# A change to a kernel

A Trainium2 kernel in raw Bass. Each change is traced through the code before it is run; then its result is given, and at the end why.

## The inputs

From the reference program:

~~~python
kernel_name = 'mk_flamingo_gated_d2_seqx_r4_61b352'
~~~

The reference program's inputs, by name, type and shape:

~~~text
x: float32 [4, 512, 512]
ctx_1024: float32 [4, 512, 256]
g_xattn: float32 [2]
g_ffn: float32 [2]
L0_xattn_Wq: float32 [128, 256]
L0_xattn_bq: float32 [128]
L0_xattn_Wk: float32 [128, 256]
L0_xattn_bk: float32 [128]
L0_ffn_pweight: float32 [512, 512, 4]
L0_ffn_nweight: float32 [512, 512, 4]
L0_ffn_exps: float32 [4]
L0_ffn_bexps: float32 [4]
L0_ffn_mask_weight: float32 [4]
L0_ffn_scale: float32 [1]
L0_ffn_pbias: float32 [512, 4]
L0_ffn_nbias: float32 [512, 4]
L0_ffn_biasscale: float32 [1]
L1_xattn_Wq: float32 [512, 2048]
L1_xattn_Wk: float32 [256, 2048]
L1_xattn_Wv: float32 [256, 2048]
L1_xattn_Wo: float32 [2048, 512]
L1_xattn_gq: float32 [128]
L1_xattn_gk: float32 [128]
L1_ffn_topk_idx: int32 [2, 256, 4]
L1_ffn_topk_weight: float32 [2, 256, 4]
L1_ffn_gate_weight: float32 [16, 352, 512]
L1_ffn_up_weight: float32 [16, 352, 512]
L1_ffn_down_weight: float32 [16, 512, 352]
~~~

## The kernel

This version passes the check below. Parts that the changes do not touch are left out, as marked.

~~~python
from contextlib import ExitStack
import concourse.bass as bass
from concourse import mybir
F32 = mybir.dt.float32
F32R = mybir.dt.float32r
I32 = mybir.dt.int32
ALU = mybir.AluOpType
ACT = mybir.ActivationFunctionType
AX_X = mybir.AxisListType.X
P = 128
B, S, D, C = 4, 512, 512, 256
NT = S // P
DT = D // P
CT = C // P
H, HD = 16, 128
NBITS = 4
E, I, TOPK = 16, 352, 4
IT = -(-I // P)
IW = [min(P, I - P * j) for j in range(IT)]
EPS = 1e-5
ROUND = 1.5 * 2.0 ** 23
BQ, BK, GQ, GK = range(4)
# ... lines 23 to 32 stand in the diff
    for key in L0_ORDER:
        if key[0] in kinds:
            found[key] = n
            n += 4
    return found, n
TURN, TURNS = numbered("ADFP")
XN, XNS = numbered("adf")
# ... lines 40 to 45 stand in the diff
    with ExitStack() as ctx:
        def sb(name, shape, dt=F32):
            return ctx.enter_context(nc.sbuf_tensor(name, shape, dt))
        def sem(name):
            return ctx.enter_context(nc.semaphore(name))
        def hi_lo(name, shape):
            return [sb(f"{name}_{part}", shape, F32R) for part in ("hi", "lo")]
        def f32(ap):
            return ap.bitcast(F32)
        x_sb = sb("x_sb", [P, B, NT, D])
        xnT = hi_lo("xnT", [P, B, DT, S])
        cT = hi_lo("cT", [P, B, CT, S])
        probT = hi_lo("probT", [P, NT, S])
        kv = hi_lo("kv", [P, 2, 2, S])
        qT = hi_lo("qT", [P, 2, S])
        oT = hi_lo("oT", [P, S])
        wq = hi_lo("wq", [P, DT * HD])
        wkv = hi_lo("wkv", [P, CT, 2 * HD])
        wo = hi_lo("wo", [P, D])
        prob = sb("prob", [P, NT, S])
# ... lines 66 to 76 stand in the diff
        small = sb("small", [P, 16])
        bit_w = sb("bit_w", [P, NBITS])
        gain = sb("gain", [P, 1])
        stats = sb("stats", [P, 4, 6])
        mean_var = sb("mean_var", [P, B, NT, 2])
        var_eps = sb("var_eps", [P, NT])
        rstd = sb("rstd", [P, B, NT])
        neg_max = sb("neg_max", [P, 2, NT])
        neg_bias = sb("neg_bias", [P, 2, NT])
        row_sum = sb("row_sum", [P, 2, NT])
        inv_sum = sb("inv_sum", [P, 2, NT])
        q_ss = sb("q_ss", [P, 2, NT])
        q_scale = sb("q_scale", [P, 2, NT])
        k_ss = sb("k_ss", [P, NT])
        k_ms = sb("k_ms", [P, NT])
        k_rs = sb("k_rs", [P, NT])
        idx = sb("idx", [P, NT, TOPK], I32)
        idx_f = sb("idx_f", [P, NT, TOPK])
# ... lines 95 to 103 stand in the diff
        w_bank = [ctx.enter_context(nc.psum_tensor(f"w_bank{i}", [P, 512], F32)) for i in range(2)]
# ... lines 105 to 118 stand in the diff
            sem("moments"), sem("var_ready"), sem("rstd_ready"), sem("xn_ready"), sem("turned"), sem("turned_hi"), sem("turned_lo"))
        qk0_mm, qk0_hi, qk0_lo, e0_mm, e0_max, e0_exp, e0_inv, e0_scaled = (
            sem("qk0_mm"), sem("qk0_hi"), sem("qk0_lo"), sem("e0_mm"), sem("e0_max"), sem("e0_exp"), sem("e0_inv"),
            sem("e0_scaled"))
        wide_mm, wide_added, bias_added = sem("wide_mm"), sem("wide_added"), sem("bias_added")
        wq_hi, wq_lo, wkv_hi, wkv_lo, wo_hi, wo_lo = (
            sem("wq_hi"), sem("wq_lo"), sem("wkv_hi"), sem("wkv_lo"), sem("wo_hi"), sem("wo_lo"))
# ... lines 126 to 133 stand in the diff
        pv_mm, o_hi, o_lo, w_mm, w_added = sem("pv_mm"), sem("o_hi"), sem("o_lo"), sem("w_mm"), sem("w_added")
        gu_hi, gu_lo, dn_hi, dn_lo = sem("gu_hi"), sem("gu_lo"), sem("dn_hi"), sem("dn_lo")
        g_mm, u_mm, silu_ready, h_ready, h_hi, h_lo, d_mm, y_added = (
            sem("g_mm"), sem("u_mm"), sem("silu_ready"), sem("h_ready"), sem("h_hi"), sem("h_lo"), sem("d_mm"),
            sem("y_added"))
# ... lines 139 to 142 left out
        def need(eng, s, per, h, k, c):
            wait(eng, s, h * (B * per) + (per * k + c))
# ... lines 145 to 149 left out
        c_area = [t[:, :, :, :].rearrange("p b j s -> p (b j s)") for t in cT]
        gu_w = [[w_area[part][:, slot * GU:(slot + 1) * GU] for part in range(2)] for slot in range(2)]
        dn_w = [[c_area[part][:, slot * DN:(slot + 1) * DN] for part in range(2)] for slot in range(2)]
        x_area = x_sb[:, 1:B, :, :].rearrange("p b i d -> p (b i d)")
        gu_stage, dn_stage = x_area[:, 0:GU], x_area[:, GU:GU + DN]
        hT = [[t[:, 0:IT, :] for t in probT],
              [t[:, :, :, :].rearrange("p a b s -> p (a b) s")[:, 0:IT, :] for t in kv]]
        def cols(area, which, dj, j):
            at = (which * DT + dj) * I + j * P
            return area[:, at:at + IW[j]]
# ... lines 160 to 188 stand in the diff
                    src = w1[n, h] if isinstance(h, int) else w1[n, bass.ds(h, 1), :, :].rearrange("a p s -> p (a s)")
                    sp.dma_start(stage[:, n, :], src).then_inc(arrived, 16)
            sp.wait_ge(bit_added, NBIT_CHUNKS)
            head_weights(0)
            with sp.Fori(1, H) as h:
                head_weights(h)
            for b in range(1, B):
                sp.wait_ge(w_added, 4 * (B * (H - 1) + b + 1))
                sp.dma_start(out_tiles[b], x_sb[:, b, :, :]).then_inc(stored, 16)
            sp.wait_ge(stored, 16 * (B - 1))
            def expert_weights(e):
                for area, w, arrived, used in ((gu_stage, w_gu, gu_in, gu_lo), (dn_stage, w_dn, dn_in, dn_lo)):
                    wait(sp, used, e)
                    src = w[e] if isinstance(e, int) else w[bass.ds(e, 1), :, :].rearrange("a p s -> p (a s)")
                    sp.dma_start(area, src).then_inc(arrived, 16)
# ... lines 204 to 206 left out
            for t in range(NT):
                sp.wait_ge(y_added, NT * (E - 1) + t + 1)
                sp.dma_start(out_tiles[0][:, t, :], x_sb[:, 0, t, :]).then_inc(stored, 16)
            sp.wait_ge(stored, 16 * (B - 1 + NT))
        @block.tensor
        def _(pe):
# ... lines 213 to 217 left out
            def turn(n, tile, ready, count):
                pe.wait_ge(ready, count)
                wait(pe, turned_lo, n - 1)
                for j in range(4):
                    last = pe.transpose(t_bank[n % 2][:, j * P:(j + 1) * P], tile[:, j * P:(j + 1) * P], ident[:])
                last.then_inc(turned, 1)
            pe.wait_ge(ident_ready, 2)
            for kind, b in L0_ORDER:
                if kind in "ADF":
                    for i in range(NT):
                        turn(TURN[kind, b] + i, xn[:, i, :], xn_ready, XN[kind.lower(), b] + i + 1)
                elif kind == "P":
# ... lines 230 to 236 stand in the diff
                            at = (n * CT + cj) * P
                            last = product(j_bank[n][:], [t[:, at:at + P] for t in w0s],
                                           [t[:, b, cj, :] for t in cT], cj == 0, cj == CT - 1)
                        last.then_inc(qk0_mm, 1)
                elif kind == "S":
# ... lines 242 to 246 left out
                elif kind in "CE":
# ... lines 248 to 250 left out
                    for i in range(NT):
# ... lines 252 to 254 left out
                        for j in range(DT):
                            last = product(w_bank[n % 2][:], [t[:, b, j, i * P:(i + 1) * P] for t in xnT],
                                           [t[:, j, :] for t in right], j == 0, j == DT - 1)
                        last.then_inc(wide_mm, 1)
            def step(h, k, proj=True, score=True, value=True):
                def scores(i):
# ... lines 261 to 263 left out
                    if i == 0:
                        need(pe, q_lo, 1, h, u, 1)
                        need(pe, kT_lo, 1, h, u, 1)
                    need(pe, p_exp, 4, h, u, i - 1)
                    product(s_bank[i % 2][:], [t[:, u % 2, i * P:(i + 1) * P] for t in qT],
                            [t[:, u % 2, 0, :] for t in kv]).then_inc(s_mm, 1)
                def probs(i):
                    if not score:
# ... lines 272 to 285 stand in the diff
                    if not value:
                        return
                    w = k - 2
                    need(pe, p_lo, 4, h, w, 4)
                    need(pe, v_lo, 1, h, w, 1)
                    need(pe, kv_copied, 2, h, k - 1, 2 if proj else 0)
                    for j in range(NT):
                        last = product(j_bank[0][:], [t[:, w % 2, 1, j * P:(j + 1) * P] for t in kv],
                                       [t[:, j, :] for t in probT], j == 0, j == NT - 1)
                    last.then_inc(pv_mm, 1)
                def project_out(i):
# ... lines 297 to 299 left out
                    if i == 0:
                        need(pe, o_lo, 1, h, w, 1)
                        wait(pe, wo_lo, h + (1 if k >= 2 else 0))
                    need(pe, w_added, 4, h, w, i - 1)
                    product(w_bank[i % 2][:], [t[:, i * P:(i + 1) * P] for t in oT],
                            [t[:] for t in wo]).then_inc(w_mm, 1)
                def key_value(half):
                    if not proj:
                        return
# ... lines 309 to 315 stand in the diff
                            need(pe, o_lo, 1, h, k - 2, 1)
                    for a in range(2):
                        t0 = (2 * half + a) * P
                        for cj in range(CT):
                            last = product(j_bank[1 - half][:, a * 2 * HD:(a + 1) * 2 * HD],
                                           [t[:, k, cj, t0:t0 + P] for t in cT],
                                           [t[:, cj, :] for t in wkv], cj == 0, cj == CT - 1)
                    last.then_inc(kv_mm, 1)
                def query():
                    if not proj:
                        return
                    wait(pe, wq_lo, h + 1)
# ... lines 328 to 330 left out
                    for dj in range(DT):
                        last = product(j_bank[1][:], [t[:, dj * HD:(dj + 1) * HD] for t in wq],
                                       [t[:, k, dj, :] for t in xnT], dj == 0, dj == DT - 1)
                    last.then_inc(q_mm, 1)
                def key_turn():
                    if not proj:
                        return
                    need(pe, k_scaled, 1, h, k, 1)
                    if score:
                        need(pe, p_lo, 4, h, k - 1, 2)
# ... lines 341 to 364 stand in the diff
                project_out(1)
                scores(3)
                query()
# ... lines 368 to 374 stand in the diff
            step(0, 0, score=False, value=False)
            step(0, 1, value=False)
            step(0, 2)
            step(0, 3)
            with pe.Fori(1, H) as h:
                for k in range(B):
                    step(h, k)
            step(H, 0, proj=False)
            step(H, 1, proj=False, score=False)
            for i in range(NT):
                turn(TURNS + i, xn[:, i, :], xn_ready, XNS + i + 1)
            def expert_step(it, k, up=True, down=True):
                def gate_up(j):
# ... lines 388 to 393 left out
                    for dj in range(DT):
                        last = product(s_bank[bank][0:IW[j], :], [cols(a, 0, dj, j) for a in gu_w[k % 2]],
                                       [t[:, 0, dj, :] for t in xnT], dj == 0, dj == DT - 1)
                    last.then_inc(g_mm, 1)
                    need_e(pe, h_ready, IT, it, k, j - 1)
                    for dj in range(DT):
                        last = product(t_bank[bank][0:IW[j], :], [cols(a, 1, dj, j) for a in gu_w[k % 2]],
                                       [t[:, 0, dj, :] for t in xnT], dj == 0, dj == DT - 1)
                    last.then_inc(u_mm, 1)
                def project_down(t):
# ... lines 404 to 411 left out
                    for j in range(IT):
                        last = product(w_bank[t % 2][:], [a[0:IW[j], j, t * P:(t + 1) * P] for a in hT[e % 2]],
                                       [a[0:IW[j], j * D:(j + 1) * D] for a in dn_w[e % 2]], j == 0, j == IT - 1)
                    last.then_inc(d_mm, 1)
# ... lines 416 to 430 left out
        def _(act):
            def copy_hi(dst, src):
                return nc.scalar.copy(dst, src)
            def turned_tile(kind, b, i, n):
                act.wait_ge(turned, n + 1)
                dst = probT[0][:, :, i * P:(i + 1) * P] if kind == "P" else xnT[0][:, b, :, i * P:(i + 1) * P]
                copy_hi(dst, t_bank[n % 2][:].rearrange("p (j q) -> p j q", j=4)).then_inc(turned_hi, 1)
            act.wait_ge(vec_in, 16)
            nc.scalar.activation(tanh_g[:], vec[:, G_X:G_X + 4], ACT.Tanh).then_inc(gates_tanh, 1)
            nc.scalar.activation(small[:, 0:NBITS], vec[:, MASK:MASK + NBITS], ACT.Tanh, scale=0.5).then_inc(
# ... lines 441 to 452 stand in the diff
                elif kind == "Q":
                    for n, bias in enumerate((BQ, BK)):
                        act.wait_ge(qk0_mm, 2 * b + n + 1)
                        wait(act, e0_mm, 4 * b)
                        nc.scalar.activation(qT[0][:, n, :], j_bank[n][:], ACT.Identity,
                                             bias=vec[:, bias:bias + 1]).then_inc(qk0_hi, 1)
                elif kind == "S":
                    def scaled(i):
                        act.wait_ge(e0_inv, PROB[kind, b] + i + 1)
                        nc.scalar.mul(prob[:, i, :], prob[:, i, :], inv_sum[:, b % 2, i:i + 1]).then_inc(e0_scaled, 1)
                    for i in range(NT):
# ... lines 464 to 467 left out
                        nc.scalar.activation(prob[:, i, :], s_bank[i % 2][:], ACT.Exp, bias=neg_max[:, b % 2, i:i + 1],
                                             accum_out=row_sum[:, b % 2, i:i + 1]).then_inc(e0_exp, 1)
                        if i:
                            scaled(i - 1)
                    scaled(NT - 1)
                elif kind == "P":
# ... lines 474 to 482 stand in the diff
                        if b % NBITS == NBITS - 1:
                            act.wait_ge(bit_added, b + 1)
                            copy_hi(wf[0][:, b // NBITS, :], bit_acc).then_inc(wf_hi, 1)
            def step(h, k, proj=True, score=True, value=True):
                def softmax(i):
                    if not score:
# ... lines 489 to 492 left out
                    nc.scalar.activation(prob[:, i, :], s_bank[i % 2][:], ACT.Exp,
                                         bias=neg_bias[:, u % 2, i:i + 1], scale=q_scale[:, u % 2, i:i + 1],
                                         accum_out=row_sum[:, u % 2, i:i + 1]).then_inc(p_exp, 1)
                def probs_hi(i):
                    if not score:
# ... lines 498 to 504 stand in the diff
                    need(act, kv_mm, 2, h, k, half + 1)
                    if half == 0:
                        need(act, kT_mm, 1, h, k - 1, 1)
                        need(act, v_lo, 1, h, k - 1, 1)
                    nc.scalar.copy(kv_raw[:, 2 * half:2 * half + 2, :],
                                   j_bank[1 - half][:].rearrange("p (a c) -> p a c", a=2)).then_inc(kv_copied, 1)
                if k == 0 and proj:
                    wait(act, wkv_in, h * 16 + 16)
                    need(act, kv_mm, 2, h, -1, 2)
                    copy_hi(wkv[0][:, :, :].rearrange("p a c -> p (a c)"), stage[:, 0, :]).then_inc(wkv_hi, 1)
                if k == 2:
                    wait(act, wo_in, h * 16 + 16)
                    need(act, w_mm, 4, h, -1, 4)
                    copy_hi(wo[0][:], stage[:, 2, :]).then_inc(wo_hi, 1)
                softmax(0)
                if k == 0 and proj:
                    wait(act, wq_in, h * 16 + 16)
                    need(act, q_mm, 1, h, -1, 1)
                    copy_hi(wq[0][:], stage[:, 1, :]).then_inc(wq_hi, 1)
                softmax(1)
                if value:
                    need(act, pv_mm, 1, h, k - 2, 1)
                    need(act, w_mm, 4, h, k - 3, 4)
                    copy_hi(oT[0][:], j_bank[0][:]).then_inc(o_hi, 1)
# ... lines 529 to 531 left out
                if proj:
                    need(act, kv_copied, 2, h, k, 2)
                    need(act, k_scaled, 1, h, k - 1, 1)
                    for i in range(NT):
                        nc.scalar.activation(ksq[:, i, :], kv_raw[:, i, 0:HD], ACT.Square, scale=HD ** -0.5,
                                             accum_out=k_ss[:, i:i + 1]).then_inc(k_squares, 1)
                probs_hi(1)
                softmax(2)
                softmax(3)
                if proj:
                    need(act, q_mm, 1, h, k, 1)
# ... lines 543 to 554 stand in the diff
            step(0, 0, score=False, value=False)
            step(0, 1, value=False)
            step(0, 2)
            step(0, 3)
            with act.Fori(1, H) as h:
                for k in range(B):
                    step(h, k)
            step(H, 0, proj=False)
            step(H, 1, proj=False, score=False)
            for i in range(NT):
                turned_tile("M", 0, i, TURNS + i)
            def gate_up_hi(it, k):
                need_e(act, gu_in, 16, it, k, 16)
                need_e(act, u_mm, IT, it, k - 2, IT)
                copy_hi(gu_w[k % 2][0], gu_stage).then_inc(gu_hi, 1)
            def expert_step(it, k, more=True):
                def silu(j):
# ... lines 572 to 574 left out
                    nc.scalar.activation(prob[0:IW[j], g, :], s_bank[g][0:IW[j], :], ACT.Silu).then_inc(silu_ready, 1)
                def inner_hi(j):
# ... lines 577 to 579 left out
                    copy_hi(hT[k % 2][0][0:IW[j], j, :],
                            prob[0:IW[j], 2 + (IT * k + j) % 2, :]).then_inc(h_hi, 1)
# ... lines 582 to 584 left out
                copy_hi(dn_w[k % 2][0], dn_stage).then_inc(dn_hi, 1)
# ... lines 586 to 592 left out
            act.wait_ge(q_mm, B * H)
            act.wait_ge(kv_mm, 2 * B * H)
# ... lines 595 to 603 left out
        def _(dve):
# ... lines 605 to 609 left out
            def lower(dst, src, hi):
                return nc.vector.tensor_tensor(dst, src, hi, ALU.subtract)
            def tile_moments(b, i):
# ... lines 613 to 615 left out
                then_wait(nc.vector.bn_stats(stats[:, n % 4, :], x_sb[:, b, i, :]))
                nc.vector.bn_aggr(mean_var[:, b, i, :], stats[:, n % 4, :]).then_inc(moments, 1)
            def turned_tile(kind, b, i, n):
                dve.wait_ge(turned_hi, n + 1)
                where = [t[:, :, i * P:(i + 1) * P] if kind == "P" else t[:, b, :, i * P:(i + 1) * P]
# ... lines 621 to 627 stand in the diff
            nc.vector.tensor_tensor(gain[:], vec[:, GQ:GQ + 1], vec[:, GK:GK + 1], ALU.mult).then_inc(gain_ready, 1)
            dve.wait_ge(gates_tanh, 1)
            dve.wait_ge(mask_tanh, 1)
            then_wait(nc.vector.tensor_scalar(small[:, 4:8], small[:, 0:4], 0.5, 0.5, ALU.mult, ALU.add))
# ... lines 632 to 643 left out
            for kind, b in L0_ORDER:
# ... lines 645 to 647 left out
                elif kind == "m":
                    dve.wait_ge(x_in[b], 16)
# ... lines 650 to 655 left out
                elif kind == "Q":
                    for n, bias in enumerate((BQ, BK)):
                        dve.wait_ge(qk0_hi, 2 * b + n + 1)
                        nc.vector.scalar_tensor_tensor(
                            out=qT[1][:, n, :], in0=j_bank[n][:], scalar=vec[:, bias:bias + 1],
                            in1=f32(qT[0][:, n, :]), op0=ALU.add, op1=ALU.subtract).then_inc(qk0_lo, 1)
# ... lines 662 to 676 left out
                elif kind in "CE":
                    for i in range(NT):
                        n = WIDE[kind, b] + i
                        dve.wait_ge(wide_mm, n + 1)
                        here = x_sb[:, b, i, :]
                        if kind == "C":
                            nc.vector.scalar_tensor_tensor(
                                out=here, in0=w_bank[n % 2][:], scalar=tanh_g[:, 0:1], in1=here,
                                op0=ALU.mult, op1=ALU.add).then_inc(wide_added, 1)
                        else:
                            dve.wait_ge(bias_added, NT * b + i + 1)
                            nc.vector.tensor_tensor(here, w_bank[n % 2][:], here, ALU.add).then_inc(wide_added, 1)
                        dve.wait_ge(wide_added, n + 1)
# ... lines 690 to 696 stand in the diff
                        wait(dve, wf_lo, j)
                        nc.vector.tensor_scalar(bit_acc, stage[:, at, :], factor, None, ALU.mult).then_inc(
                            bit_added, 1)
                    else:
                        nc.vector.scalar_tensor_tensor(out=bit_acc, in0=stage[:, at, :], scalar=factor, in1=bit_acc,
                                                       op0=ALU.mult, op1=ALU.add).then_inc(bit_added, 1)
                    dve.wait_ge(bit_added, b + 1)
                    if b == NBIT_CHUNKS - 1:
                        steps = float(2 ** NBITS - 1)
                        then_wait(nc.vector.tensor_scalar(bias_t, bit_acc, -1.0, 1.0, ALU.max, ALU.min))
                        then_wait(nc.vector.tensor_scalar(bias_t, bias_t, steps, None, ALU.mult))
                        then_wait(nc.vector.tensor_scalar(bias_t, bias_t, ROUND, None, ALU.add))
                        then_wait(nc.vector.tensor_scalar(bias_t, bias_t, -ROUND, 1.0 / steps, ALU.add, ALU.mult))
                        nc.vector.tensor_scalar(bias_t, bias_t, vec[:, BSCALE:BSCALE + 1], tanh_g[:, 2:3],
                                                ALU.mult, ALU.mult).then_inc(bias_ready, 1)
            dve.wait_ge(idx_in, 32)
            then_wait(nc.vector.tensor_copy(idx_f[:], idx[:]))
            for e in range(E):
                then_wait(nc.vector.scalar_tensor_tensor(
                    out=picked[:], in0=idx_f[:], scalar=float(e), in1=topw[:], op0=ALU.is_equal, op1=ALU.mult))
                then_wait(nc.vector.tensor_reduce(share[:, :, e:e + 1], picked[:], AX_X, ALU.add))
            then_wait(nc.vector.tensor_scalar(share[:], share[:], tanh_g[:, 3:4], None, ALU.mult))
            own_max, own_inv = sem("own_max"), sem("own_inv")
            def step(h, k, proj=True, score=True, value=True):
                def maximum(i):
                    if not score:
                        return
                    u = k - 1
# ... lines 725 to 730 stand in the diff
                    nc.vector.tensor_tensor(neg_bias[:, u % 2, i:i + 1], neg_max[:, u % 2, i:i + 1],
                                            q_scale[:, u % 2, i:i + 1], ALU.mult).then_inc(s_max, 1)
                def probs_lo(i):
                    if not score:
# ... lines 735 to 741 stand in the diff
                    w = k - 2
                    need(dve, w_mm, 4, h, w, i + 1)
                    if i == 0:
                        need(dve, own_inv, 2, h, w, 2)
                    here = x_sb[:, w % B, i, :]
                    nc.vector.scalar_tensor_tensor(out=here, in0=w_bank[i % 2][:], scalar=inv_sum[:, w % 2, i:i + 1],
# ... lines 748 to 753 stand in the diff
                    need(dve, own_inv, 2, h, w, 1)
                    nc.vector.tensor_scalar(inv_sum[:, w % 2, :], inv_sum[:, w % 2, :], tanh_g[:, 1:2], None,
                                            ALU.mult).then_inc(own_inv, 1)
                    need(dve, o_hi, 1, h, w, 1)
                    lower(oT[1][:], j_bank[0][:], f32(oT[0][:])).then_inc(o_lo, 1)
                if proj:
                    need(dve, kv_copied, 2, h, k, 2)
                    need(dve, pv_mm, 1, h, k - 2, 1)
                    nc.vector.tensor_copy(kv[0][:, k % 2, 1, :].rearrange("p (j c) -> p j c", j=NT),
                                          kv_raw[:, :, HD:2 * HD]).then_inc(v_hi, 1)
# ... lines 764 to 786 stand in the diff
            step(0, 0, score=False, value=False)
            step(0, 1, value=False)
            step(0, 2)
            step(0, 3)
            with dve.Fori(1, H) as h:
                for k in range(B):
                    step(h, k)
# ... lines 794 to 799 stand in the diff
            for i in range(NT):
                turned_tile("M", 0, i, TURNS + i)
            def expert_step(it, k, up=True, down=True):
# ... lines 803 to 811 left out
                def add(t):
# ... lines 813 to 816 left out
                    here = x_sb[:, 0, t, :]
                    at = it * 2 + e
                    factor = share[:, t, at:at + 1] if isinstance(at, int) else share[:, t, bass.ds(at, 1)]
                    nc.vector.scalar_tensor_tensor(out=here, in0=w_bank[t % 2][:], scalar=factor, in1=here,
                                                   op0=ALU.mult, op1=ALU.add).then_inc(y_added, 1)
# ... lines 822 to 835 left out
        def _(pool):
# ... lines 837 to 841 left out
            def lower(dst, src, hi):
                return nc.gpsimd.tensor_tensor(dst, src, hi, ALU.subtract)
            def inverse_deviations(n, b):
                pool.wait_ge(moments, NT * (n + 1))
                wait(pool, rstd_ready, n)
                nc.gpsimd.tensor_tensor(var_eps[:], mean_var[:, b, :, 1], eps[:], ALU.add).then_inc(var_ready, 1)
                pool.wait_ge(var_ready, n + 1)
                nc.gpsimd.tensor_tensor(rstd[:, b, :], var_eps[:], minus_half[:], ALU.pow).then_inc(
                    rstd_ready, 1)
            nc.gpsimd.memset(ident[:], 0.0).then_inc(ident_ready, 1)
            pool.wait_ge(ident_ready, 1)
            nc.gpsimd.affine_select(out=ident[:], in_=ident[:], compare_op=ALU.not_equal, fill=1.0, base=0,
                                    pattern=[[-1, P]], channel_multiplier=1).then_inc(ident_ready, 1)
# ... lines 855 to 867 stand in the diff
                    pool.wait_ge(bias_ready, 1)
                    pool.wait_ge(xn_ready, XN["d", b] + NT)
                    for i in range(NT):
# ... lines 871 to 898 stand in the diff
                nc.gpsimd.tensor_tensor(k_rs[:], k_ms[:], minus_half[:], ALU.pow).then_inc(k_own, 1)
                need(pool, k_own, 2, h, k, 2)
                keys = kv_raw[:, :, 0:HD]
                nc.gpsimd.tensor_tensor(keys, keys, k_rs[:].unsqueeze(2).to_broadcast([P, NT, HD]),
                                        ALU.mult).then_inc(k_scaled, 1)
# ... lines 904 to 918 stand in the diff
            def expert_step(it, k, more=True):
                def inner_lo(j):
                    need_e(pool, h_hi, IT, it, k, j + 1)
                    lower(hT[k % 2][1][0:IW[j], j, :], prob[0:IW[j], 2 + (IT * k + j) % 2, :],
                          f32(hT[k % 2][0][0:IW[j], j, :])).then_inc(h_lo, 1)
                need_e(pool, dn_hi, 1, it, k, 1)
                lower(dn_w[k % 2][1], dn_stage, f32(dn_w[k % 2][0])).then_inc(dn_lo, 1)
# ... lines 926 to 938 left out
def kernel(**inputs):
# ... lines 940 to 945 left out
    ctxT = a["ctx_1024"].transpose(0, 2, 1).reshape(B, CT, P, S)
# ... lines 947 to 951 left out
    w0 = np.stack([a[n].T.reshape(CT, P, P).transpose(1, 0, 2) for n in ("L0_xattn_Wq", "L0_xattn_Wk")], axis=1)
    planes = np.stack([a[n].transpose(2, 1, 0).reshape(NBITS, DT, P, D) for n in ("L0_ffn_pweight", "L0_ffn_nweight")],
# ... lines 954 to 956 left out
    bits = np.concatenate([planes.reshape(DT * NBITS, 2, P, D), bias], axis=0)
    wk, wv = (a[n].reshape(CT, P, H, HD).transpose(2, 1, 0, 3) for n in ("L1_xattn_Wk", "L1_xattn_Wv"))
    wkv = np.stack([wk, wv], axis=3).reshape(H, P, CT * 2 * HD)
    wq = a["L1_xattn_Wq"].reshape(DT, P, H, HD).transpose(2, 1, 0, 3).reshape(H, P, DT * HD)
# ... lines 961 to 971 left out
        "topk_w": by_tile(a["L1_ffn_topk_weight"]),
# ... lines 973 to 981 left out
~~~

## The check

Each version is built for the chip and then run in the instruction-level simulator with its race detector on. The run must end, and the outputs must be finite and agree with the reference within bounds. A version can fail by a data race, a semaphore race, a deadlock, NaN or inf, wrong values, a read of memory that it has not written, or a refusal by the build. The simulator fills memory that was never written with NaN and refuses most reads of bytes that still belong to an earlier tile.

## Change 1, to the kernel above

~~~diff
--- before.py
+++ after.py
@@ -23,10 +23,9 @@
 G_X, G_F, EXPS, BEXPS, MASK, SCALE, BSCALE = 4, 6, 8, 12, 16, 20, 21
 NVEC = 22
 L0_ORDER = [(word[0], int(word[1:])) for word in """
-    K0 K1 m0 a0 A0 Q0 K2 m1 a1 A1 S0 K3 K4 G0 G1 P0 G2 G3 C0 Q1 S1 G4 G5 G6 d0 D0 P1 m2 G7 a2 A2 G8 G9 C1 G10 G11 G12
-    Q2 S2 G13 G14 G15 d1 D1 P2 m3 G16 G17 a3 A3 G18 G19 C2 B0 B1 Q3 S3 E0 d2 D2 P3 E1 f0 F0 C3 B2 f1 F1 d3 D3 E2 B3
-    f2 F2 E3 f3 F3""".split()]
-NSPLIT = 1 + B
+    K0 K1 Q0 K2 S0 m0 a0 A0 K3 K4 P0 m1 G0 G1 C0 G2 Q1 S1 G3 a1 A1 P1 G4 G5 d0 D0 G6 m2 C1 G7 G8 G9 Q2 S2 G10 a2 A2
+    P2 G11 G12 d1 D1 G13 m3 C2 G14 G15 G16 G17 G18 G19 B0 B1 E0 Q3 S3 a3 A3 E1 f0 F0 d2 D2 P3 B2 C3 E2 f1 F1 d3 D3
+    B3 f2 F2 E3 f3 F3""".split()]
 NBIT_CHUNKS = (DT + 1) * NBITS
 def numbered(kinds):
     found, n = {}, 0
@@ -40,6 +39,7 @@
 MOMENTS, NMOMENTS = numbered("mCE")
 WIDE, WIDES = numbered("CE")
 PROB, PROBS = numbered("S")
+P_BANK = (1, 0, 1, 1)
 def flamingo_kernel(nc, x, ctxT, vecs, w0, bits, w1, w_gu, w_dn, topk_idx, topk_w, out):
     x_tiles = x.rearrange("(b i p) d -> b p i d", b=B, p=P)
     out_tiles = out.rearrange("(b i p) d -> b p i d", b=B, p=P)
@@ -66,11 +66,10 @@
         xn = sb("xn", [P, NT, D])
         stage = sb("stage", [P, 4, S])
         kv_raw = sb("kv_raw", [P, NT, 2 * HD])
-        sq = sb("sq", [P, S])
-        ksq = sb("ksq", [P, NT, HD])
+        sqs = hi_lo("sqs", [P, S])
         ident = sb("ident", [P, P])
         vec = sb("vec", [P, NVEC])
-        ones = sb("ones", [P, 1])
+        ones = sb("ones", [P, 2], F32R)
         minus_half = sb("minus_half", [P, NT])
         eps = sb("eps", [P, NT])
         tanh_g = sb("tanh_g", [P, 4])
@@ -95,9 +94,12 @@
         topw = sb("topw", [P, NT, TOPK])
         picked = sb("picked", [P, NT, TOPK])
         share = sb("share", [P, NT, E])
+        sq = xn[:, 0, :]
+        ksq = xn[:, 1, :].rearrange("p (i c) -> p i c", i=NT)
         bias_t = kv_raw[:, 0:2, :].rearrange("p a c -> p (a c)")
         bit_acc = kv_raw[:, 2:4, :].rearrange("p a c -> p (a c)")
         w0s = oT
+        split_stage = [bias_t, stage[:, 0:2, :], stage[:, 2:4, :], x_sb[:, B - 1, 0:2, :], x_sb[:, B - 1, 2:4, :]]
         wf = [t[:, :, :, :].rearrange("p a b c -> p (a b) c") for t in kv]
         s_bank = [ctx.enter_context(nc.psum_tensor(f"s_bank{i}", [P, 512], F32)) for i in range(2)]
         t_bank = [ctx.enter_context(nc.psum_tensor(f"t_bank{i}", [P, 512], F32)) for i in range(2)]
@@ -105,14 +107,15 @@
         j_bank = [ctx.enter_context(nc.psum_tensor(f"j_bank{i}", [P, 512], F32)) for i in range(2)]
         vec_in, idx_in = sem("vec_in"), sem("idx_in")
         x_in = [sem(f"x_in{b}") for b in range(B)]
-        chunk_in = [sem(f"chunk_in{i}") for i in range(2)]
+        split_in = [sem(f"split_in{i}") for i in range(1 + B)]
+        planes_in = [sem(f"planes_in{i}") for i in range(2)]
         wq_in, wkv_in, wo_in = sem("wq_in"), sem("wkv_in"), sem("wo_in")
         gu_in, dn_in, stored = sem("gu_in"), sem("dn_in"), sem("stored")
         ident_ready, const_ready, gain_ready = sem("ident_ready"), sem("const_ready"), sem("gain_ready")
         gates_tanh, mask_tanh, bit_w_ready, share_ready = (
             sem("gates_tanh"), sem("mask_tanh"), sem("bit_w_ready"), sem("share_ready"))
         dve_own, pool_own = sem("dve_own"), sem("pool_own")
-        chunk_hi, chunk_lo = sem("chunk_hi"), sem("chunk_lo")
+        split_hi, split_lo = sem("split_hi"), sem("split_lo")
         bit_tanh, bit_diff, bit_added = sem("bit_tanh"), sem("bit_diff"), sem("bit_added")
         wf_hi, wf_lo, bias_ready = sem("wf_hi"), sem("wf_lo"), sem("bias_ready")
         moments, var_ready, rstd_ready, xn_ready, turned, turned_hi, turned_lo = (
@@ -126,8 +129,8 @@
         kv_mm, kv_copied, k_squares, k_scaled, v_hi, v_lo = (
             sem("kv_mm"), sem("kv_copied"), sem("k_squares"), sem("k_scaled"), sem("v_hi"), sem("v_lo"))
         kT_mm, kT_hi, kT_lo = sem("kT_mm"), sem("kT_hi"), sem("kT_lo")
-        q_mm, q_hi, q_lo, q_squared, q_ss_mm, q_ss_out, q_scale_ready = (
-            sem("q_mm"), sem("q_hi"), sem("q_lo"), sem("q_squared"), sem("q_ss_mm"), sem("q_ss_out"),
+        q_mm, q_hi, q_lo, q_squared, sq_lo, q_ss_mm, q_ss_out, q_scale_ready = (
+            sem("q_mm"), sem("q_hi"), sem("q_lo"), sem("q_squared"), sem("sq_lo"), sem("q_ss_mm"), sem("q_ss_out"),
             sem("q_scale_ready"))
         s_mm, s_max, p_exp, p_turned, p_hi, p_lo = (
             sem("s_mm"), sem("s_max"), sem("p_exp"), sem("p_turned"), sem("p_hi"), sem("p_lo"))
@@ -160,29 +163,34 @@
         block = ctx.enter_context(nc.Block())
         @block.sync
         def _(sp):
-            sp.dma_start(x_sb[:, 0, :, :], x_tiles[0]).then_inc(x_in[0], 16)
+            def context(b):
+                sp.dma_start(split_stage[1 + b], ctxT[b].rearrange("j p s -> p j s")).then_inc(split_in[1 + b], 16)
+            def rows(b):
+                sp.dma_start(x_sb[:, b, :, :], x_tiles[b]).then_inc(x_in[b], 16)
+            def planes(g):
+                if g < 2:
+                    sp.wait_ge(split_lo, 2 + g)
+                else:
+                    sp.wait_ge(bit_added, g - 1)
+                at = 2 * (g % 2)
+                sp.dma_start(stage[:, at:at + 2, :], bits[g].rearrange("w p s -> p w s")).then_inc(
+                    planes_in[g % 2], 16)
+            sp.dma_start(split_stage[0], w0).then_inc(split_in[0], 16)
+            context(0)
             sp.dma_start(vec[:], vecs).then_inc(vec_in, 16)
-            def chunk(r):
-                if r - 2 >= NSPLIT:
-                    sp.wait_ge(bit_added, r - 2 - NSPLIT + 1)
-                elif r >= 2:
-                    sp.wait_ge(chunk_lo, r - 1)
-                at = 2 * (r % 2)
-                if r == 0:
-                    sp.dma_start(stage[:, at, :], w0).then_inc(chunk_in[r % 2], 16)
-                elif r < NSPLIT:
-                    sp.dma_start(stage[:, at:at + 2, :], ctxT[r - 1].rearrange("j p s -> p j s")).then_inc(
-                        chunk_in[r % 2], 16)
-                else:
-                    sp.dma_start(stage[:, at:at + 2, :], bits[r - NSPLIT].rearrange("w p s -> p w s")).then_inc(
-                        chunk_in[r % 2], 16)
-            for r in range(NSPLIT + NBIT_CHUNKS):
-                chunk(r)
-                if 1 <= r < B:
-                    sp.dma_start(x_sb[:, r, :, :], x_tiles[r]).then_inc(x_in[r], 16)
-                if r == B:
-                    sp.dma_start(idx[:], topk_idx).then_inc(idx_in, 16)
-                    sp.dma_start(topw[:], topk_w).then_inc(idx_in, 16)
+            rows(0)
+            for b in range(1, B):
+                context(b)
+            rows(1)
+            for g in range(NBIT_CHUNKS):
+                planes(g)
+                if g == 1:
+                    rows(2)
+                if g == 3:
+                    sp.wait_ge(split_lo, 1 + B)
+                    rows(3)
+            sp.dma_start(idx[:], topk_idx).then_inc(idx_in, 16)
+            sp.dma_start(topw[:], topk_w).then_inc(idx_in, 16)
             def head_weights(h):
                 for n, (arrived, used) in enumerate(((wkv_in, wkv_lo), (wq_in, wq_lo), (wo_in, wo_lo))):
                     wait(sp, used, h)
@@ -230,7 +238,7 @@
                     for i in range(NT):
                         turn(TURN[kind, b] + i, prob[:, i, :], e0_scaled, PROB["S", b] + i + 1)
                 elif kind == "Q":
-                    pe.wait_ge(chunk_lo, 2 + b)
+                    pe.wait_ge(split_lo, 2 + b)
                     wait(pe, qk0_lo, 2 * b)
                     for n in range(2):
                         for cj in range(CT):
@@ -272,14 +280,12 @@
                         return
                     u = k - 1
                     need(pe, p_exp, 4, h, u, i + 1)
-                    if i == 0:
+                    if i == 1:
                         need(pe, q_ss_out, 1, h, u, 1)
-                    elif i == 3 and proj:
-                        need(pe, kT_lo, 1, h, k, 1)
                     else:
-                        need(pe, p_lo, 4, h, u, i - 1)
+                        need(pe, p_lo, 4, h, u, (0, None, 1, 3)[i])
                     for j in range(4):
-                        last = pe.transpose(t_bank[i % 2][:, j * P:(j + 1) * P], prob[:, i, j * P:(j + 1) * P],
+                        last = pe.transpose(t_bank[P_BANK[i]][:, j * P:(j + 1) * P], prob[:, i, j * P:(j + 1) * P],
                                             ident[:])
                     last.then_inc(p_turned, 1)
                 def values():
@@ -309,7 +315,7 @@
                     if half == 0:
                         wait(pe, wkv_lo, h + 1)
                         need(pe, q_lo, 1, h, k - 1, 1)
-                        need(pe, q_squared, 1, h, k - 1, 1)
+                        need(pe, q_squared, 2, h, k - 1, 2)
                     else:
                         need(pe, kv_copied, 2, h, k - 1, 2)
                         if value:
@@ -341,24 +347,27 @@
                     else:
                         pe.wait_ge(turned_lo, TURNS)
                     for j in range(NT):
-                        last = pe.transpose(t_bank[1][:, j * P:(j + 1) * P], kv_raw[:, j, 0:HD], ident[:])
+                        last = pe.transpose(t_bank[0][:, j * P:(j + 1) * P], kv_raw[:, j, 0:HD], ident[:])
                     last.then_inc(kT_mm, 1)
                 def query_squares():
-                    if not proj:
-                        return
-                    need(pe, q_squared, 1, h, k, 1)
-                    if score:
-                        need(pe, p_lo, 4, h, k - 1, 3)
-                    for i in range(NT):
-                        last = pe.matmul(t_bank[0][:, i:i + 1], sq[:, i * P:(i + 1) * P], ones[:], start=True,
+                    if not score:
+                        return
+                    u = k - 1
+                    need(pe, sq_lo, 1, h, u, 1)
+                    need(pe, kT_lo, 1, h, u, 1)
+                    for i in range(NT):
+                        here = slice(i * P, (i + 1) * P)
+                        pe.matmul(t_bank[0][:, 2 * i:2 * i + 2], sqs[0][:, here], ones[:], start=True, stop=False)
+                        last = pe.matmul(t_bank[0][:, 2 * i:2 * i + 2], sqs[1][:, here], ones[:], start=False,
                                          stop=True)
                     last.then_inc(q_ss_mm, 1)
                 scores(0)
                 scores(1)
+                query_squares()
                 values()
                 key_value(0)
+                probs(0)
                 key_value(1)
-                probs(0)
                 project_out(0)
                 scores(2)
                 probs(1)
@@ -368,7 +377,6 @@
                 probs(2)
                 key_turn()
                 project_out(2)
-                query_squares()
                 probs(3)
                 project_out(3)
             pe.wait_ge(const_ready, 2)
@@ -441,12 +449,8 @@
                 mask_tanh, 1)
             for kind, b in L0_ORDER:
                 if kind == "K":
-                    act.wait_ge(chunk_in[b % 2], 16 * (b // 2 + 1))
-                    at = 2 * (b % 2)
-                    if b == 0:
-                        copy_hi(w0s[0][:], stage[:, at, :]).then_inc(chunk_hi, 1)
-                    else:
-                        copy_hi(cT[0][:, b - 1, :, :], stage[:, at:at + 2, :]).then_inc(chunk_hi, 1)
+                    act.wait_ge(split_in[b], 16)
+                    copy_hi(w0s[0][:] if b == 0 else cT[0][:, b - 1, :, :], split_stage[b]).then_inc(split_hi, 1)
                 elif kind in "ADF":
                     for i in range(NT):
                         turned_tile(kind, b, i, TURN[kind, b] + i)
@@ -474,9 +478,8 @@
                     for i in range(NT):
                         turned_tile(kind, b, i, TURN[kind, b] + i)
                 elif kind == "G":
-                    r = NSPLIT + b
-                    act.wait_ge(chunk_in[r % 2], 16 * (r // 2 + 1))
-                    at = 2 * (r % 2)
+                    act.wait_ge(planes_in[b % 2], 16 * (b // 2 + 1))
+                    at = 2 * (b % 2)
                     if b < DT * NBITS:
                         nc.scalar.activation(stage[:, at:at + 2, :], stage[:, at:at + 2, :], ACT.Tanh,
                                              scale=0.5).then_inc(bit_tanh, 1)
@@ -498,7 +501,7 @@
                         return
                     need(act, p_turned, 4, h, k - 1, i + 1)
                     copy_hi(probT[0][:, :, i * P:(i + 1) * P],
-                            t_bank[i % 2][:].rearrange("p (j q) -> p j q", j=4)).then_inc(p_hi, 1)
+                            t_bank[P_BANK[i]][:].rearrange("p (j q) -> p j q", j=4)).then_inc(p_hi, 1)
                 def key_value_rows(half):
                     if not proj:
                         return
@@ -543,12 +546,13 @@
                     need(act, s_mm, 4, h, k - 2, 4)
                     copy_hi(qT[0][:, k % 2, :], j_bank[1][:]).then_inc(q_hi, 1)
                     need(act, q_ss_mm, 1, h, k - 1, 1)
+                    nc.scalar.activation(sqs[0][:], j_bank[1][:], ACT.Square).then_inc(q_squared, 1)
                     nc.scalar.activation(sq[:], j_bank[1][:], ACT.Square).then_inc(q_squared, 1)
                 probs_hi(2)
                 if proj:
                     need(act, kT_mm, 1, h, k, 1)
                     need(act, s_mm, 4, h, k - 2, 4)
-                    nc.scalar.activation(kv[0][:, k % 2, 0, :], t_bank[1][:], ACT.Copy,
+                    nc.scalar.activation(kv[0][:, k % 2, 0, :], t_bank[0][:], ACT.Copy,
                                          scale=gain[:]).then_inc(kT_hi, 1)
                 probs_hi(3)
             act.wait_ge(gain_ready, 1)
@@ -621,7 +625,7 @@
                          for t in (probT if kind == "P" else xnT)]
                 lower(where[1], t_bank[n % 2][:].rearrange("p (j q) -> p j q", j=4), f32(where[0])).then_inc(
                     turned_lo, 1)
-            nc.vector.memset(ones[:], 1.0).then_inc(const_ready, 1)
+            nc.vector.memset(f32(ones[:]), 1.0).then_inc(const_ready, 1)
             nc.vector.memset(minus_half[:], -0.5).then_inc(const_ready, 1)
             nc.vector.memset(eps[:], EPS).then_inc(const_ready, 1)
             dve.wait_ge(vec_in, 16)
@@ -690,7 +694,7 @@
                         tile_moments(b, i)
                 elif kind == "G":
                     j, n = divmod(b, NBITS)
-                    at = 2 * ((NSPLIT + b) % 2)
+                    at = 2 * (b % 2)
                     factor = bit_w[:, n:n + 1] if j < DT else vec[:, BEXPS + n:BEXPS + n + 1]
                     dve.wait_ge(bit_diff, b + 1)
                     if n == 0:
@@ -725,6 +729,10 @@
                     need(dve, s_mm, 4, h, u, i + 1)
                     nc.vector.tensor_reduce(neg_max[:, u % 2, i:i + 1], s_bank[i % 2][:], AX_X, ALU.max,
                                             negate=True).then_inc(own_max, 1)
+                def shift(i):
+                    if not score:
+                        return
+                    u = k - 1
                     if i == 0:
                         need(dve, q_scale_ready, 1, h, u, 1)
                     need(dve, own_max, 4, h, u, i + 1)
@@ -735,7 +743,7 @@
                         return
                     need(dve, p_hi, 4, h, k - 1, i + 1)
                     hi, lo = [t[:, :, i * P:(i + 1) * P] for t in probT]
-                    lower(lo, t_bank[i % 2][:].rearrange("p (j q) -> p j q", j=4), f32(hi)).then_inc(p_lo, 1)
+                    lower(lo, t_bank[P_BANK[i]][:].rearrange("p (j q) -> p j q", j=4), f32(hi)).then_inc(p_lo, 1)
                 def add(i):
                     if not value:
                         return
@@ -748,6 +756,12 @@
                                                    in1=here, op0=ALU.mult, op1=ALU.add).then_inc(w_added, 1)
                 maximum(0)
                 maximum(1)
+                if score:
+                    need(dve, q_ss_mm, 1, h, k - 1, 1)
+                    nc.vector.tensor_scalar(q_ss[:, (k - 1) % 2, :], t_bank[0][:, 0:2 * NT:2], HD * EPS, None,
+                                            ALU.add).then_inc(q_ss_out, 1)
+                shift(0)
+                shift(1)
                 if value:
                     w = k - 2
                     nc.vector.reciprocal(inv_sum[:, w % 2, :], row_sum[:, w % 2, :]).then_inc(own_inv, 1)
@@ -764,23 +778,21 @@
                 probs_lo(0)
                 add(0)
                 maximum(2)
+                shift(2)
                 probs_lo(1)
                 add(1)
                 maximum(3)
+                shift(3)
                 if proj:
                     need(dve, q_hi, 1, h, k, 1)
-                    need(dve, q_squared, 1, h, k, 1)
+                    need(dve, q_squared, 2, h, k, 2)
                     lower(qT[1][:, k % 2, :], j_bank[1][:], f32(qT[0][:, k % 2, :])).then_inc(q_lo, 1)
                 probs_lo(2)
                 if proj:
                     need(dve, kT_hi, 1, h, k, 1)
                     nc.vector.scalar_tensor_tensor(
-                        out=kv[1][:, k % 2, 0, :], in0=t_bank[1][:], scalar=gain[:], in1=f32(kv[0][:, k % 2, 0, :]),
+                        out=kv[1][:, k % 2, 0, :], in0=t_bank[0][:], scalar=gain[:], in1=f32(kv[0][:, k % 2, 0, :]),
                         op0=ALU.mult, op1=ALU.subtract).then_inc(kT_lo, 1)
-                if proj:
-                    need(dve, q_ss_mm, 1, h, k, 1)
-                    nc.vector.tensor_scalar(q_ss[:, k % 2, :], t_bank[0][:, 0:NT], HD * EPS, None,
-                                            ALU.add).then_inc(q_ss_out, 1)
                 add(2)
                 probs_lo(3)
                 add(3)
@@ -794,6 +806,8 @@
             dve.wait_ge(w_added, 4 * (B * (H - 1) + 1))
             for i in range(NT):
                 tile_moments(0, i)
+            dve.wait_ge(sq_lo, B * H)
+            dve.wait_ge(k_squares, 4 * B * H)
             norm(0, NMOMENTS // NT, last_turn)
             step(H, 0, proj=False)
             step(H, 1, proj=False, score=False)
@@ -855,13 +869,9 @@
             pool.wait_ge(const_ready, 3)
             for kind, b in L0_ORDER:
                 if kind == "K":
-                    pool.wait_ge(chunk_hi, b + 1)
-                    at = 2 * (b % 2)
-                    if b == 0:
-                        lower(w0s[1][:], stage[:, at, :], f32(w0s[0][:])).then_inc(chunk_lo, 1)
-                    else:
-                        lower(cT[1][:, b - 1, :, :], stage[:, at:at + 2, :], f32(cT[0][:, b - 1, :, :])).then_inc(
-                            chunk_lo, 1)
+                    pool.wait_ge(split_hi, b + 1)
+                    hi, lo = [t[:] if b == 0 else t[:, b - 1, :, :] for t in (w0s if b == 0 else cT)]
+                    lower(lo, split_stage[b], f32(hi)).then_inc(split_lo, 1)
                 elif kind in "mCE":
                     inverse_deviations(MOMENTS[kind, b] // NT, b)
                 elif kind == "B":
@@ -871,28 +881,33 @@
                         nc.gpsimd.tensor_tensor(x_sb[:, b, i, :], x_sb[:, b, i, :], bias_t,
                                                 ALU.add).then_inc(bias_added, 1)
                 elif kind == "G":
-                    r = NSPLIT + b
-                    at = 2 * (r % 2)
+                    at = 2 * (b % 2)
                     if b < DT * NBITS:
                         pool.wait_ge(bit_tanh, b + 1)
                     else:
-                        pool.wait_ge(chunk_in[r % 2], 16 * (r // 2 + 1))
+                        pool.wait_ge(planes_in[b % 2], 16 * (b // 2 + 1))
                     nc.gpsimd.tensor_tensor(stage[:, at, :], stage[:, at, :], stage[:, at + 1, :],
                                             ALU.subtract).then_inc(bit_diff, 1)
                     if b < DT * NBITS and b % NBITS == NBITS - 1:
                         pool.wait_ge(wf_hi, b // NBITS + 1)
                         lower(wf[1][:, b // NBITS, :], bit_acc, f32(wf[0][:, b // NBITS, :])).then_inc(wf_lo, 1)
-            def split_lo(dst, slot, h, hi_done, lo_done):
+            def lower_weights(dst, slot, h, hi_done, lo_done):
                 hi, lo = dst
                 wait(pool, hi_done, h + 1)
                 lower(lo, stage[:, slot, :], f32(hi)).then_inc(lo_done, 1)
             k_own = sem("k_own")
-            def step(h, k):
+            def query_scale(h, u):
+                need(pool, q_ss_out, 1, h, u, 1)
+                nc.gpsimd.tensor_tensor(q_scale[:, u % 2, :], q_ss[:, u % 2, :], minus_half[:],
+                                        ALU.pow).then_inc(q_scale_ready, 1)
+            def step(h, k, score=True):
+                if score:
+                    query_scale(h, k - 1)
                 if k == 0:
-                    split_lo([t[:, :, :].rearrange("p a c -> p (a c)") for t in wkv], 0, h, wkv_hi, wkv_lo)
-                    split_lo([t[:] for t in wq], 1, h, wq_hi, wq_lo)
+                    lower_weights([t[:, :, :].rearrange("p a c -> p (a c)") for t in wkv], 0, h, wkv_hi, wkv_lo)
+                    lower_weights([t[:] for t in wq], 1, h, wq_hi, wq_lo)
                 if k == 2:
-                    split_lo([t[:] for t in wo], 2, h, wo_hi, wo_lo)
+                    lower_weights([t[:] for t in wo], 2, h, wo_hi, wo_lo)
                 need(pool, k_squares, 4, h, k, 4)
                 nc.gpsimd.tensor_tensor(k_ms[:], k_ss[:], eps[:], ALU.add).then_inc(k_own, 1)
                 need(pool, k_own, 2, h, k, 1)
@@ -904,15 +919,16 @@
                 hi, lo = [t[:, k % 2, 1, :].rearrange("p (j c) -> p j c", j=NT) for t in kv]
                 need(pool, v_hi, 1, h, k, 1)
                 lower(lo, kv_raw[:, :, HD:2 * HD], f32(hi)).then_inc(v_lo, 1)
-                need(pool, q_ss_out, 1, h, k, 1)
-                nc.gpsimd.tensor_tensor(q_scale[:, k % 2, :], q_ss[:, k % 2, :], minus_half[:],
-                                        ALU.pow).then_inc(q_scale_ready, 1)
-            for k in range(B):
+                need(pool, q_squared, 2, h, k, 2)
+                lower(sqs[1][:], sq[:], f32(sqs[0][:])).then_inc(sq_lo, 1)
+            step(0, 0, score=False)
+            for k in range(1, B):
                 step(0, k)
             with pool.Fori(1, H) as h:
                 for k in range(B):
                     step(h, k)
             inverse_deviations(NMOMENTS // NT, 0)
+            query_scale(H, -1)
             def gate_up_lo(it, k):
                 need_e(pool, gu_hi, 1, it, k, 1)
                 lower(gu_w[k % 2][1], gu_stage, f32(gu_w[k % 2][0])).then_inc(gu_lo, 1)
~~~

### Trace

1. Hunks in order.
 - `L0_ORDER` is reordered, `NSPLIT` goes and `P_BANK = (1, 0, 1, 1)` comes.
 - `sqs` (F32R hi/lo) is new; `sq` and `ksq` become views of `xn[:, 0]` and `xn[:, 1]`; `ones` becomes [P, 2] F32R.
 - `split_stage` puts w0 in `bias_t`, contexts 0/1 in `stage`, and 2/3 in `x_sb[:, 3]`. Semaphores `split_in`, `planes_in`, `split_hi` and `split_lo` replace the chunk ones, and `sq_lo` is new.
 - sync: `context`, `rows` and `planes`.
 - tensor: `probs` banks and waits, `q_squared` counted by 2, `key_turn` on `t_bank[0]`, `query_squares` moved a step later, `probs(0)` ahead of `key_value(1)`.
 - scalar: K, G, `probs_hi`, two Squares, kT from `t_bank[0]`.
 - vector: `shift` split from `maximum`, the `q_ss` read moved, two waits before the last `norm`.
 - gpsimd: K, G, `query_scale`, the `sqs[1]` split.

2. Order list. Is each item preceded by what it uses? Every a/d/f is followed by its own A/D/F before the next norm, so the one `xn` buffer alternates. S0 P0 C0 S1 P1 C1 S2 P2 C2 S3 P3 C3 keep `prob` and `probT` in turn. A(b) precedes P(b), d(b) precedes B(b), B(b) precedes E(b), and G19 precedes B0. Tensor, scalar, vector and gpsimd walk the same list and the `numbered` tables follow it. An a(b) lies between m(b) and C(b), and a d(b) between C(b) and E(b), so `rstd[:, b]` is consumed before it is rewritten. Nothing here waits on a later item.

3. Staging. `planes(0)` waits `split_lo >= 2` (w0 and context 0), then overwrites `stage[0:2]`, which held context 0. `planes(1)` waits 3, covering context 1 in `stage[2:4]`. For g >= 2, `bit_added >= g - 1` means chunk g-2 is consumed, e.g. g=19 waits 18. `rows(3)` waits `split_lo >= 5`, so contexts 2 and 3 in `x_sb[:, 3]` are read by scalar and gpsimd (gpsimd waits `split_hi`). It sits after `planes(3)`, which needs only G1. G1 follows K4, and m3 comes after G13. `rows(1)` needs no wait and `rows(2)` follows `planes(1)`. Could w0 in `bias_t` be clobbered? `bias_t` is written next at G19, after `bit_diff` 20 from gpsimd, whose K0 came earlier. Each `split_in` carries one DMA and is waited at the full 16, the form the Trainium skill's DMA page asks for. Shapes agree: [P, 512] for w0, [P, 2, 512] for contexts.

4. `xn` aliases. Does the first head's Square write `xn` while layer 0 still reads it? Scalar's `turned_tile` for F3 waited on `turned`, so the transposes have read it. At the end, `norm` rewrites `xn` after `sq_lo >= B * H` = 64 and `k_squares >= 256`. The first says gpsimd read the last `sq`, which itself followed `q_squared`; the second says all `ksq` writes ended. Both come from step (15, 3), which needs nothing after this point on vector. Later steps have `proj=False` and write neither view.

5. `t_bank[0]` in step k, u = k-1: query squares, `probs(1)`, `key_turn`.
 - Squares wait `kT_lo` for u: vector's last read of the prior kT, itself after `kT_hi`.
 - `probs(1)` waits `q_ss_out` for u: the read of the squares.
 - `key_turn` waits `p_lo` 4u+2: `probs_lo(1)` is done.

 `t_bank[1]`: `probs(0)` waits 4u, all earlier tiles; `probs(2)` waits 4u+1; `probs(3)` waits 4u+3, which is `probs_lo(2)`. For step (0, 1) the count 4u is 0; does layer 0 still hold bank 1? `key_turn` of step (0, 0) waited `turned_lo >= TURNS`. After step (H, 0), `values` in step (H, 1) waits all `p_lo` before the final turns. `p_lo` follows `p_hi`, so no two engines meet in a bank.

6. Query squares arithmetic. Each i runs `start=True` with the hi half into columns 2i:2i+2, then `start=False` with the lo half. The Trainium skill's PSUM page says a starting matmul clears bits over the bank, not data. The previous group is already complete, so columns 0, 2, 4 and 6 survive and `0:2 * NT:2` reads four of them. `ones` is 1.0, exact in either reading of the bytes, and written before `const_ready`; its two columns give identical sums. `sqs[0]` and `sqs[1]` are written through F32R destinations like the other splits. One new operand form is the fp32 `memset` under an F32R matmul operand; no printed line refuses it.

7. Reuse of `sqs` and `sq`. Scalar waits `q_ss_mm` for k-1 before both Squares. Tensor's squares waited `sq_lo` for k-1, so gpsimd had read `sq` and `sqs[0]`. Gpsimd writes `sqs[1]` only after both new Squares. `q_lo` and `key_value(0)` wait 2 per query, so both scalar reads of `j_bank[1]` end before vector reads it or tensor rewrites it.

8. Deadlock over the moved scale. Step k: tensor runs `scores(0)`, `scores(1)` (their `p_exp` counts 4u-1 and 4u belong to earlier steps), then squares on `sq_lo` from gpsimd step k-1. Vector does both maxima, the `q_ss` read, then `shift(0)` on `q_scale_ready`. Gpsimd starts step k with `query_scale`, so it has finished step k-1 and waits only on `q_ss_out`. At k=0, wkv lowering stands behind it; does tensor need `wkv_lo` first? No: `key_value(0)` comes after squares. Scalar copies wkv before `softmax(0)`. wq's copy follows `softmax(0)`, already released by `shift(0)`.

9. The rest of the step. `probs(0)` before `key_value(1)` waits only on `softmax(0)` and old `p_lo`. `scores(2)` needs that exp, `maximum(2)`/`shift(2)` follow, and `scores(3)` needs `softmax(2)`, released by `shift(2)`. `probs(3)` needs `probs_lo(2)`, which stands ahead of kT and `add(2)` on vector; `project_out(2)` precedes `probs(3)`. No cycle closes.

10. Edges. For h=16, u=-1: `need` gives 64 and slot (-1) % 2 = 1, equal to 3 % 2; `query_scale(H, -1)` fills it after `inverse_deviations`, whose moments vector issues first. `q_scale` slot reuse: `q_ss_out` for u follows `s_mm` for u, and `scores(0)` waited the `p_exp` of u-1's third tile, past all of u-2. Counts balance at 64 for `q_ss_mm`, `q_ss_out` and `sq_lo`, and 128 for `q_squared`.

11. Space: `sq` and `ksq` free 4 KiB, `sqs` takes 4 KiB, `ones` grows by 4 bytes; seven semaphores replace two, plus `sq_lo`.

12. No fault was found. The riskiest new access is the final `norm` over `xn`, closed by `dve.wait_ge(sq_lo, B * H)` and the `k_squares` wait; next is the shared `t_bank[0]`, closed by `need(pe, kT_lo, 1, h, u, 1)`. The remaining doubt is the builder's view of the F32R `ones`. The forecast is a pass.

Verdict before the run: it passes the check (chance of passing: 80 in 100).

### Result

The version passed the check.

## Why change 1 passed

A near version failed with a data race:

~~~text
PsumBankConflict: PSUM bank conflict (core 0): Activation READ(t_bank0) and the earlier PE WRITE(t_bank0) both use PSUM bank 2, partitions 0-31, and nothing orders them: the earlier instruction is PE instruction #852 and engine Activation is only synchronized with PE instructions through #848.
Prior Instruction I-1247 :  PE Matmult out=[dt.float32@t_bank0_set+384:[[512, 128], [1, 128]]] in=[dt.float32@ident_set:[[128, 128], [1, 128]], dt.float32@prob_set+1920:[[2048, 128], [1, 128]]] start_tensor_calc=True stop_tensor_calc=True is_transpose=True tile_size=(128, 128) tile_position=(0, 0)  update:S[p_turned]++1
[cut]
~~~

From that version to this one (the hunks that bear on the fault; 2 others are left out):

~~~diff
--- before.py
+++ after.py
@@ -40,4 +40,5 @@
 WIDE, WIDES = numbered("CE")
 PROB, PROBS = numbered("S")
+P_BANK = (1, 0, 1, 1)
 def flamingo_kernel(nc, x, ctxT, vecs, w0, bits, w1, w_gu, w_dn, topk_idx, topk_w, out):
     x_tiles = x.rearrange("(b i p) d -> b p i d", b=B, p=P)
@@ -283,7 +284,7 @@
                         need(pe, q_ss_out, 1, h, u, 1)
                     else:
-                        need(pe, p_lo, 4, h, u, i - 1)
+                        need(pe, p_lo, 4, h, u, (0, None, 1, 3)[i])
                     for j in range(4):
-                        last = pe.transpose(t_bank[(i + 1) % 2][:, j * P:(j + 1) * P], prob[:, i, j * P:(j + 1) * P],
+                        last = pe.transpose(t_bank[P_BANK[i]][:, j * P:(j + 1) * P], prob[:, i, j * P:(j + 1) * P],
                                             ident[:])
                     last.then_inc(p_turned, 1)
@@ -501,5 +502,5 @@
                     need(act, p_turned, 4, h, k - 1, i + 1)
                     copy_hi(probT[0][:, :, i * P:(i + 1) * P],
-                            t_bank[(i + 1) % 2][:].rearrange("p (j q) -> p j q", j=4)).then_inc(p_hi, 1)
+                            t_bank[P_BANK[i]][:].rearrange("p (j q) -> p j q", j=4)).then_inc(p_hi, 1)
                 def key_value_rows(half):
                     if not proj:
@@ -743,5 +744,5 @@
                     need(dve, p_hi, 4, h, k - 1, i + 1)
                     hi, lo = [t[:, :, i * P:(i + 1) * P] for t in probT]
-                    lower(lo, t_bank[(i + 1) % 2][:].rearrange("p (j q) -> p j q", j=4), f32(hi)).then_inc(p_lo, 1)
+                    lower(lo, t_bank[P_BANK[i]][:].rearrange("p (j q) -> p j q", j=4), f32(hi)).then_inc(p_lo, 1)
                 def add(i):
                     if not value:
~~~

The likeliest break is `t_bank[0]`, which now holds the query squares, `probs(1)` and the key turn. After `key_turn`, scalar reads it with `scale=gain[:]` for `kT_hi`, and vector reads it for `kT_lo`. The passing version keeps every later probability tile of that step off the bank: `P_BANK = (1, 0, 1, 1)` sends `probs(3)` to bank 1, where `(0, None, 1, 3)[i]` makes it wait for `probs_lo(2)`, the last reader there. The next write to `t_bank[0]` is `query_squares`, which waits `need(pe, kT_lo, 1, h, u, 1)`.

The near version used `t_bank[(i + 1) % 2]`, so `probs(3)` wrote bank 0 after the key turn, waiting only for `p_exp` 4u+4 and `p_lo` 4u+2, and neither count covers the kT readers. In the message `prob_set+1920` is 3 * 512 + 384, the last transpose of tile 3. Activation is synchronized through #848, four instructions before #852, so its read is likely the `kT_hi` copy after `kT_mm`. In the kernel before the change, key turn and `probs(3)` shared bank 1, but `need(pe, kT_lo, 1, h, k, 1)` ordered them.

The rule, from the message and the Trainium skill's PSUM page: a TensorE write and a ScalarE read of one bank and quadrant must be ordered.

On a chip. No chip run of this version is shown, and a pass in the simulator leaves that open.

The trace in hindsight. The forecast was right. Step 5 decided it: it named every user of `t_bank[0]` within a step and closed the kT readers with `kT_lo`, and bank 1 with count 4u+3. One claim in step 9 is false, without effect on the forecast: `scores(3)` does not need `softmax(2)`. Its `need(pe, p_exp, 4, h, u, i - 1)` asks for 4u+2, which `softmax(1)` gives after `shift(1)`, so the real wait is earlier and still closes no cycle. Step 10's call order also matters: the near version, in a hunk not printed here, ran `query_scale(H, -1)` first. That call waits `q_ss_out` 64, given only after `norm`, so a hang is likely there (not run). Steps 4 and 10 rest on the left-out body of `norm`. The result settles the doubt over the fp32 `memset` of F32R `ones`: the build takes it.

To carry over. When a change moves a result into another PSUM bank, list every later writer of that bank in the same step and check that each waits for the last reader on every engine, not only for the readers of its own tile series.
